# A change to a kernel

A Trainium2 kernel in raw Bass. Each change is traced through the code before it is run; then its result is given, and at the end why.

## The inputs

From the reference program:

~~~python
kernel_name = 'mk_prb_d2_jaxref_r8_c2f5c0'
~~~

The reference program's inputs, by name, type and shape:

~~~text
L0_attn_x: float32 [4, 512, 256]
L0_attn_wq: float32 [256, 256]
L0_attn_bq: float32 [256]
L0_attn_wk: float32 [256, 256]
L0_attn_bk: float32 [256]
L0_attn_wv: float32 [256, 256]
L0_attn_bv: float32 [256]
L0_attn_wo: float32 [256, 256]
L0_attn_bo: float32 [256]
L0_ffn_router_weight: float32 [32, 256]
L0_ffn_e_bias: float32 [32]
L0_ffn_Wg: float32 [32, 176, 256]
L0_ffn_Wu: float32 [32, 176, 256]
L0_ffn_Wd: float32 [32, 256, 176]
L0_ffn_sWg: float32 [352, 256]
L0_ffn_sWu: float32 [352, 256]
L0_ffn_sWd: float32 [256, 352]
L1_attn_Wq: float32 [16, 256]
L1_attn_Wk: float32 [16, 256]
L1_attn_Wog: float32 [256, 256]
L1_attn_Wig: float32 [256, 256]
L1_attn_g_weight: float32 [256]
L1_ffn_gate_weight: float32 [8, 256]
L1_ffn_gate_w: float32 [8, 176, 256]
L1_ffn_up_w: float32 [8, 176, 256]
L1_ffn_down_w: float32 [8, 256, 176]
L1_ffn_sh_gate_w: float32 [352, 256]
L1_ffn_sh_up_w: float32 [352, 256]
L1_ffn_sh_down_w: float32 [256, 352]
~~~

## The kernel

This version passes the check below. Parts that the changes do not touch are left out, as marked.

~~~python
from contextlib import ExitStack
import numpy as np
import concourse.bass as bass
from concourse import mybir
F32 = mybir.dt.float32
F32R = mybir.dt.float32r
ALU = mybir.AluOpType
ACT = mybir.ActivationFunctionType
AX_X = mybir.AxisListType.X
P = 128
D = 256
KD = D // P
BATCH, SEQ = 4, 512
T = BATCH * SEQ
BLK = 512
NBLK = T // BLK
NT = T // P
HEAD = 16
LN_EPS = 1e-5
E0, G0, F0 = 32, 8, 176
# ... lines 21 to 26 left out
KC0, KC1 = 2 * E0 + 1, 2 * E1 + 1
# ... lines 28 to 30 left out
C_ID, C_HEADS, C_CAUSAL, C_START, C_TRI = 0, P, 2 * P, 3 * P, 3 * P + SEQ
C_ALL = C_TRI + G0 * G0 + G1 * G1 + E1 * E1 + 2
C_EPS, C_TINY = C_ALL - 2, C_ALL - 1
C_HSEL = C_ALL
C_ALL += 2 * (D // HEAD)
TINY = 1e-8
V_BQ, V_BO, V_GW, V_ROUTE0 = 0, 2, 4, 6
# ... lines 38 to 49 stand in the diff
ROUTE_AT = LOGITS_AT + 1
# ... lines 51 to 57 stand in the diff
SW = D + D // HEAD
R_BKV, R_EB = 0, 2 * D
R_ALL = R_EB + E0
class Phase:
    def __init__(self, layer, half, first):
        self.layer, self.half, self.first = layer, half, first
        self.tiles = (TILES0, TILES1)[layer]
        self.kc = (KC0, KC1)[layer]
        self.pairs = (self.tiles - 1) // 2
        self.rest = self.tiles - 2 * self.pairs
        self.peel = {0: COMB0_AT // 4 + 1, 1: HALF_DONE // 4 + 1}.get(2 * layer + half, self.pairs)
        self.last = first + self.tiles
PHASES = []
# ... lines 71 to 76 left out
    half = int(ph.layer == 1)
# ... lines 78 to 80 left out
def build(nc, x_t, x_nat, w_attn, vecs, rows, consts, w_gla, moe0, moe1, expand0, expand1, out_t):
    with ExitStack() as ctx:
# ... lines 83 to 86 left out
        def f(ap):
            return ap.bitcast(F32)
        banks = ctx.enter_context(nc.psum_tensor("banks", [P, 8, BLK], F32))
        bank = [banks[:, i, :] for i in range(8)]
        x = sb("x", [P, KD, T])
        xn = sb("xn", [P, KD, T])
        xn_hi = sb("xn_hi", [P, KD, T], F32R)
        xn_lo = sb("xn_lo", [P, KD, T], F32R)
        square = sb("square", [P, 2, KD, BLK])
        std = sb("std", [P, 2, BLK])
        x_tok = x[:].rearrange("p k (c j d) -> p (k c) j d", c=2, d=D)
        turned = square[:].rearrange("p a k n -> p (a k n)").rearrange("p (q j d) -> p q j d", j=2, d=D)
        bn = sb("bn", [P, NT, 6])
        mean_var = sb("mean_var", [P, NT, 2])
        rstd = sb("rstd", [P, NT])
        cst = sb("cst", [P, C_ALL])
# ... lines 103 to 110 left out
        w_raw = sb("w_raw", [P, 2, 3 * D])
# ... lines 112 to 115 left out
        e_raw = sb("e_raw", [P, 2, P])
# ... lines 117 to 169 left out
        const_in = sem("const_in")
        small_in = sem("small_in")
        const_made = sem("const_made")
        raw_in = [sem(f"raw_in{b}") for b in range(2)]
        x_t_in = sem("x_t_in")
        token_tp = sem("token_tp")
        var_done = sem("var_done")
        std_done = sem("std_done")
        nat_normed = sem("nat_normed")
        norm_tp = sem("norm_tp")
        normed = sem("normed")
        norm_hi = sem("norm_hi")
        norm_lo = sem("norm_lo")
# ... lines 183 to 185 left out
        score_done = sem("score_done")
        comb_done = sem("comb_done")
        comb_tp = sem("comb_tp")
        comb_t_done = sem("comb_t_done")
# ... lines 190 to 197 left out
        q_biased = sem("q_biased")
# ... lines 199 to 204 left out
        state_masked = sem("state_masked")
# ... lines 206 to 208 left out
        attn_nat = sem("attn_nat")
# ... lines 210 to 213 left out
        attn_done = sem("attn_done")
# ... lines 215 to 217 left out
        gu_lo_done = sem("gu_lo_done")
        dn_hi_done = sem("dn_hi_done")
        dn_lo_done = sem("dn_lo_done")
# ... lines 221 to 229 left out
        acc_read = sem("acc_read")
# ... lines 231 to 234 left out
        tokens_out = sem("tokens_out")
# ... lines 236 to 266 left out
        def _(sp):
            def tokens_in(c):
                sp.dma_start(x_tok[:, c], x_nat[blk(c), :].rearrange("(j p) d -> p j d", p=P))\
                    .then_inc(x_in[c], 16)
            tokens_in(0)
            sp.dma_start(cst[:], consts).then_inc(const_in, 16)
            tokens_in(1)
            sp.dma_start(vec[:], vecs).then_inc(const_in, 16)
            sp.dma_start(row[:], rows.partition_broadcast(P)).then_inc(const_in, 16)
# ... lines 276 to 282 stand in the diff
                sp.dma_start(w_raw[:, n % 2, :], src[m]).then_inc(raw_in[n % 2], 16)
                sp.dma_start(e_raw[0:ph.kc, n % 2, :], sel[m]).then_inc(raw_in[n % 2], 16)
            for ph in PHASES:
                if ph.layer == 1 and ph.half == 0:
                    sp.wait_ge(attn_nat, NT)
                    sp.dma_start(w1_raw[:], w_gla).then_inc(small_in, 16)
                for m in range(2):
                    n = ph.first + m
                    if n >= 2:
                        sp.wait_ge(dn_lo_done, n - 1)
                        sp.wait_ge(gu_lo_done, n - 1)
                    load_tile(ph, n, m)
                with sp.Fori(0, (ph.tiles - 2) // 2) as i:
                    for j in range(2):
                        n = ph.first + 2 + j
                        sp.wait_ge(dn_lo_done, 2 * i + (n - 1))
                        sp.wait_ge(gu_lo_done, 2 * i + (n - 1))
                        src, sel = ((moe0, expand0), (moe1, expand1))[ph.layer]
                        b = n % 2
                        sp.dma_start(w_raw[:, b, :], src[bass.ds(2 * i + (2 + j), 1), :, :]
                                     .rearrange("a p n -> p (a n)")).then_inc(raw_in[b], 16)
                        sp.dma_start(e_raw[0:ph.kc, b, :], sel[bass.ds(2 * i + (2 + j), 1), :, :]
                                     .rearrange("a p n -> p (a n)")).then_inc(raw_in[b], 16)
                if ph.tiles % 2:
                    n = ph.last - 1
                    sp.wait_ge(dn_lo_done, n - 1)
                    sp.wait_ge(gu_lo_done, n - 1)
                    load_tile(ph, n, ph.tiles - 1)
            for half in range(2):
                for a in range(4):
                    kd, c = a // 2, 2 * half + a % 2
                    sp.wait_ge(acc_read, 8 + 4 * half + a + 1)
                    if half == 0:
                        sp.wait_ge(y_added, c + 1)
                    sp.dma_start(out_t[:, kd, blk(c)], x[:, kd, blk(c)]).then_inc(stored, 16)
            sp.wait_ge(stored, 16 * 8)
        @block.gpsimd
        def _(pool):
            nc.gpsimd.memset(mean_w[:], 1.0 / D)
            nc.gpsimd.memset(ones[:], 1.0)
            nc.gpsimd.memset(state[:], 0.0).then_inc(const_made, 1)
            nc.gpsimd.memset(f(kv_hi[:, :, 2 * D:2 * D + 2]), 1.0).then_inc(const_made, 1)
            nc.gpsimd.memset(f(kv_lo[:, :, 2 * D:2 * D + 2]), 0.0).then_inc(const_made, 1)
            nc.gpsimd.memset(f(zero[:]), 0.0).then_inc(const_made, 1)
# ... lines 327 to 330 left out
            for n, (hi, lo, raw) in enumerate(parts):
                nc.gpsimd.tensor_copy(hi, raw).then_inc(small_hi_done, 1)
                pool.wait_ge(small_hi_done, n + 1)
                nc.gpsimd.tensor_tensor(lo, raw, f(hi), ALU.subtract).then_inc(small_lo_done, 1)
# ... lines 335 to 338 left out
            def attention_parts(b):
                if b >= 1:
                    pool.wait_ge(state_mm, 2 * b)
                for t in range(4 * b, 4 * b + 4):
                    pool.wait_ge(kv_biased, t + 1)
                    v = (slice(None), t % 4, slice(D, 2 * D))
                    split(kv_hi[v], kv_lo[v], kv[v], value_hi_done, t + 1)
                k = (slice(None), slice(None), slice(0, D))
                pool.wait_ge(kv_full, b + 1)
                split(kv_hi[k], kv_lo[k], kv[k], kv_hi_done, b + 1).then_inc(kv_lo_done, 1)
                pool.wait_ge(q_full, b + 1)
# ... lines 350 to 355 stand in the diff
                pool.wait_ge(attn_hi_done, b + 1)
                nc.gpsimd.tensor_tensor(a_lo[:, :, b % 2, :], xn[:, :, blk(b)], f(a_hi[:, :, b % 2, :]),
                                        ALU.subtract).then_inc(attn_lo_done, 1)
            for b in range(BATCH):
                attention_parts(b)
                if b >= 1:
                    output_low(b - 1)
# ... lines 363 to 369 stand in the diff
                    pool.wait_ge(norm_hi, n)
                    nc.gpsimd.tensor_tensor(xn_lo[:, :, cols], xn[:, :, cols], f(xn_hi[:, :, cols]),
                                            ALU.subtract).then_inc(norm_lo, 1)
            pool.wait_ge(attn_nat, NT)
            for z in (q_bd[:], k_bd[:], e_bd[:], f(kq_hi[:]), f(kq_lo[:])):
                last = nc.gpsimd.memset(z, 0.0)
            last.then_inc(pool_chain, 1)
            norm_parts(0)
# ... lines 378 to 386 left out
            pool.wait_ge(pool_chain, 2 + BATCH)
            for b in range(BATCH):
                own = (slice(None), slice(None), slice(None), b, slice(32 * b, 32 * b + HEAD))
                nc.gpsimd.tensor_tensor(kq_lo[own], raw, f(kq_hi[own]), ALU.subtract).then_inc(small_lo_done, 1)
# ... lines 391 to 403 left out
            for c in range(NBLK + 1):
                if c < NBLK:
# ... lines 406 to 408 left out
                    nc.gpsimd.tensor_tensor(a_lo[:, :, c % 2, :], xn[:, :, blk(c)], f(a_hi[:, :, c % 2, :]),
                                            ALU.subtract).then_inc(o_lo_done, 1)
# ... lines 411 to 415 left out
        def _(pe):
# ... lines 417 to 420 left out
                return pe.matmul(out, wl[wsl], mh[msl], start=False, stop=stop, skip_group_check=True)
            XN = (xn_hi, xn_lo)
            W0, WO = (w0_hi, w0_lo), (wo_hi, wo_lo)
            KQ, OG = (kq_hi, kq_lo), (og_hi, og_lo)
# ... lines 425 to 432 stand in the diff
                                          x_tok[:, c, j, k * P:(k + 1) * P], cst[:, C_ID:C_ID + P])
                mm.then_inc(norm_tp, 1)
            def logits(tiles, to, n_e, v0):
                for t in tiles:
                    at = t % 8 * n_e
                    for k in range(KD):
                        mm = pe.matmul(to[:, at:at + P], xn[:, k, t * P:(t + 1) * P],
                                       vec[:, v0 + k * P:v0 + (k + 1) * P], start=k == 0, stop=k == 1)
# ... lines 441 to 474 stand in the diff
                mm.then_inc(kv_mm, 1)
            def query_product(b, m):
                if m == 0:
                    pe.wait_ge(kv_biased, 4 * b + 4)
                else:
                    pe.wait_ge(q_biased, 2 * b + 1)
                for k in range(KD):
                    mm = three(side, W0, (everything, k, slice(m * P, m * P + P)),
                               XN, (everything, k, blk(b)), k == 0, k == 1)
                mm.then_inc(q_mm, 1)
            def state_product(b, hb):
                pe.wait_ge(kv_lo_done, b + 1)
# ... lines 487 to 495 stand in the diff
                mm.then_inc(state_mm, 1)
            def ratio_product(t):
                b, j = t // 4, t % 4
                pe.wait_ge(state_lo_done, b + 1)
                pe.wait_ge(q_lo_done, b + 1)
                if j:
                    pe.wait_ge(attn_nat, t)
# ... lines 503 to 509 stand in the diff
                mm.then_inc(ratio_mm, 1)
            def attn_turn(b, k):
# ... lines 512 to 519 stand in the diff
                mm.then_inc(attn_tp, 1)
            def out_product(b, m, start):
                pe.wait_ge(attn_lo_done, b + 1)
                for k in range(KD):
                    mm = three(bank[4 + 2 * m + b % 2][:], WO, (everything, k, slice(m * P, m * P + P)),
                               (a_hi, a_lo), (everything, k, b % 2, everything), start and k == 0, False)
                mm.then_inc(projected, 1)
            def step0(n, end):
                b, m = n // FRAME, n % FRAME
                if b < BATCH and m < QUERY_AT:
# ... lines 530 to 535 stand in the diff
                    state_product(b, end)
                elif b >= 1 and m == TURN_AT:
                    attn_turn(b - 1, end)
                elif 2 <= b < BATCH and m == OUT_PARTS_AT:
                    out_product(b - 2, end, False)
                elif n == COMB0_AT:
                    pe.wait_ge(comb_done, 2)
                    if end == 0:
                        pe.wait_ge(attn_done, 2 * BATCH)
                    else:
                        pe.wait_ge(comb_t_done, 3)
                    combine_turn(2 + end, KC0, side)
            def turn_tokens(half, q):
                if q == 0:
                    pe.wait_ge(acc_read, 4 * (half + 1))
                    if half == 1:
                        pe.wait_ge(comb_t_done, NBLK + 2)
                else:
                    pe.wait_ge(tokens_out, QUARTERS * half + q)
                for j in range(2):
                    t = 8 * half + 2 * q + j
                    for k in range(KD):
                        mm = pe.transpose(side[:, j * D + k * P:j * D + (k + 1) * P],
# ... lines 559 to 565 stand in the diff
                else:
                    pe.wait_ge(normed, n)
                for k in range(KD):
                    for j in range(2):
                        mm = pe.transpose(side[:, (2 * k + j) * P:(2 * k + j + 1) * P],
# ... lines 571 to 577 stand in the diff
                else:
                    pe.wait_ge(gla_act, 1)
                for b in range(BATCH):
                    for k in range(KD):
                        mm = three(side[:], KQ, (everything, k, w, b, everything),
                                   XN, (everything, k, blk(b)), b == 0 and k == 0, b == 3 and k == 1)
                mm.then_inc(gla_kq_mm, 1)
            def combine1(half, s):
                c = 2 * half + s
                pe.wait_ge(comb_done, 3 + half)
                if s == 1:
                    pe.wait_ge(comb_t_done, NBLK + c)
# ... lines 590 to 592 left out
            def chunk_front(i):
                pe.wait_ge(chunk_in, i + 1)
                if i == 0:
                    pe.wait_ge(gla_ready, 1)
                    pe.wait_ge(comb_t_done, 2 * NBLK)
# ... lines 598 to 603 left out
                pe.transpose(side[:, D:D + P], e_bd[:, i].rearrange("p b s -> p (b s)"),
                             cst[:, C_ID:C_ID + P]).then_inc(v_tp, 1)
                pe.matmul(side[:, D + P:D + 2 * P], k_bd[:, i].rearrange("p b s -> p (b s)"),
                          q_bd[:, i].rearrange("p b s -> p (b s)"), start=True, stop=True).then_inc(sc_mm, 1)
            def chunk_back(i):
# ... lines 609 to 614 left out
                for m in range(KD):
# ... lines 616 to 618 left out
                    mm = pe.matmul(o, s_st[:, i % 2, m * P:(m + 1) * P],
                                   q_bd[:, i].rearrange("p b s -> p (b s)"), start=False, stop=True,
                                   skip_group_check=True)
                mm.then_inc(o_mm, 1)
            def mean_square(c):
# ... lines 624 to 626 left out
                for t in range(4 * c, 4 * c + 4):
                    j = t % 4
                    for k in range(KD):
                        mm = pe.matmul(side[:, t:t + P], square[:, c % 2, k, j * P:(j + 1) * P],
                                       mean_w[:], start=k == 0, stop=k == 1)
                mm.then_inc(ms_mm, 1)
# ... lines 633 to 639 left out
            def gate_product(c, m):
# ... lines 641 to 645 left out
                for k in range(KD):
                    three(side[:], OG, (everything, k, slice(D + m * P, D + m * P + P)),
                          XN, (everything, k, blk(c)), k == 0, False)
                for k in range(KD):
                    mm = three(side[:], OG, (everything, k, slice(m * P, m * P + P)),
# ... lines 651 to 662 stand in the diff
                elif half == 1 and KQ_AT <= n < KQ_AT + 2:
                    recurrence_product(n - KQ_AT)
                elif half == 1 and CHUNKS_AT <= n < MEAN_AT:
                    chunk_front(n - CHUNKS_AT)
                elif half == 1 and MEAN_AT <= n < OUT_AT:
                    mean_square(n - MEAN_AT)
                elif half == 1 and OUT_AT <= n < OUT_AT + 3 * NBLK:
# ... lines 670 to 677 left out
            def unit_front(ph, i, tb, ub, beside=False):
                par, s, u, tile = tb % 2, ub % 2, 4 * i + ub, 2 * i + tb
                toks = blk(2 * ph.half + s)
                pe.wait_ge(gu_lo_done, tile + 1)
                if needed(u):
                    pe.wait_ge(weighted, u)
                pe.matmul(bank[2][:], e_sel[0:ph.kc, par, :], comb_t[0:ph.kc, toks],
                          start=True, stop=True).then_inc(cw_mm, 1)
                if needed(u):
                    pe.wait_ge(silu_done, u)
                for k in range(KD):
                    mm = three(bank[0][:], (w_gu_hi, w_gu_lo), (everything, par, slice(k * P, k * P + P)),
                               XN, (everything, k, toks), k == 0, k == 1)
                mm.then_inc(gate_mm, 1)
                if beside:
                    step(ph, ub, 0)
                if needed(u):
                    pe.wait_ge(hid_done, u)
                for k in range(KD):
                    mm = three(bank[1][:], (w_gu_hi, w_gu_lo), (everything, par, slice(D + k * P, D + k * P + P)),
                               XN, (everything, k, toks), k == 0, k == 1)
                mm.then_inc(up_mm, 1)
            def unit_down(ph, i, tb, ub, last=False):
                par, s, u, tile = tb % 2, ub % 2, 4 * i + ub, 2 * i + tb
                pe.wait_ge(dn_lo_done, tile + 1)
                pe.wait_ge(h_lo_done, u + 1)
                for m in range(KD):
                    mm = three(bank[4 + 2 * m + s][:], (w_dn_hi, w_dn_lo), (everything, par, slice(m * P, m * P + P)),
                               (h_hi, h_lo), (everything, s, everything), False, last)
                mm.then_inc(down_mm, 1)
            def step(ph, u, end):
                n = aside(ph, u)
                if ph is PHASES[0]:
                    step0(u, end)
                elif end == 0:
# ... lines 713 to 715 left out
            def experts(ph, begin):
                t0 = ph.first
                def two_tiles(i, tb, ub, beside=False):
                    for j in range(4):
                        unit_front(ph, i, tb + (j + 1) // 2, ub + j + 1, beside)
# ... lines 721 to 727 stand in the diff
                    two_tiles(0, t0 + 2 * i, 2 * t0 + 4 * i, True)
                if ph.peel < ph.pairs:
                    with pe.Fori(ph.peel, ph.pairs) as i:
                        two_tiles(i, t0, 2 * t0)
                beside = ph.layer == 1
# ... lines 733 to 743 stand in the diff
            def begin_half1():
                for m in range(KD):
                    for s in range(2):
                        pe.wait_ge(acc_read, 2 * m + s + 1)
                        out_product(2 + s, m, True)
            def begin1(half):
                def go():
                    for a in range(4):
                        if half == 1:
                            pe.wait_ge(acc_read, 8 + a + 1)
# ... lines 754 to 768 stand in the diff
            def norm_std(c):
                act.wait_ge(var_done, c + 1)
                nc.scalar.activation(rstd[:, 4 * c:4 * c + 4], mean_var[:, 4 * c:4 * c + 4, 1], ACT.Sqrt,
                                     bias=cst[:, C_EPS:C_EPS + 1]).then_inc(std_done, 1)
            def norm_parts(c):
                act.wait_ge(norm_tp, c + 1)
                nc.scalar.copy(xn[:, :, blk(c)], banks[:, 4 + 2 * (c % 2):6 + 2 * (c % 2), :]).then_inc(normed, 1)
                act.wait_ge(normed, c + 1)
                nc.scalar.copy(xn_hi[:, :, blk(c)], xn[:, :, blk(c)]).then_inc(norm_hi, 1)
# ... lines 778 to 799 stand in the diff
                act.wait_ge(q_min, 2 * b + 2)
                nc.scalar.activation(q_exp, q_exp, ACT.Exp).then_inc(q_exped, 1)
            def attn_evac(b, k):
                act.wait_ge(attn_tp, 2 * b + k + 1)
                nc.scalar.copy(xn[:, k, blk(b)], side).then_inc(attn_done, 1)
            def attn_high(b):
                act.wait_ge(attn_done, 2 * b + 2)
                if b >= 2:
                    act.wait_ge(projected, 2 * (b - 1))
# ... lines 809 to 814 stand in the diff
                    attn_evac(b - 1, end)
                if n == COMB0_AT:
                    comb_copy(2 + end, 2 + end, KC0, side)
                if b >= 1 and m == OUT_PARTS_AT and end == 1:
                    attn_high(b - 1)
            def chunk_act(i):
# ... lines 821 to 823 left out
                nc.scalar.copy(v_nat[:, i % 2, :], side[:, 0:D])
                nc.scalar.copy(ke[:, i % 2, :], side[:, D:D + P]).then_inc(v_done, 1)
# ... lines 826 to 833 left out
            def o_square(c):
# ... lines 835 to 837 left out
                nc.scalar.activation(square[:, c % 2], xn[:, :, blk(c)], ACT.Square).then_inc(osq_done, 1)
            def o_high(c):
                if c >= 2:
                    act.wait_ge(go_mm, 2 * (c - 1))
                nc.scalar.copy(a_hi[:, :, c % 2, :], xn[:, :, blk(c)]).then_inc(o_hi_done, 1)
# ... lines 843 to 848 stand in the diff
                    nc.scalar.copy(turned[:, q], side.rearrange("p (j d) -> p j d", d=D)).then_inc(tokens_out, 1)
                elif n == STD_AT:
                    act.wait_ge(var_done, NBLK + half + 1)
                    nc.scalar.activation(rstd[:, tiles], mean_var[:, tiles, 1], ACT.Sqrt, bias=eps)\
# ... lines 853 to 859 stand in the diff
                    if half == 1:
                        act.wait_ge(gla_kq_mm, 1)
                        nc.scalar.activation(rec_q[:], side[:], ACT.Silu).then_inc(gla_act, 1)
                    act.wait_ge(score_done, 3 + half)
                    nc.scalar.activation(pick[:, tiles, 0:E1], score[:, tiles, 0:E1], ACT.Exp)\
                        .then_inc(softmax_exp, 1)
                elif COMB_AT <= n < HALF_DONE:
                    c = 2 * half + n - COMB_AT
                    comb_copy(c, NBLK + c, KC1, side)
                elif half == 1 and n == KQ_AT + 1:
                    act.wait_ge(gla_kq_mm, 2)
                    nc.scalar.activation(rec_k[:], side[:], ACT.Sigmoid).then_inc(gla_act, 1)
                    act.wait_ge(gla_act, 2)
                    nc.scalar.activation(std[:, 0, :], rec_k[:], ACT.Sigmoid, scale=-1.0).then_inc(gla_act, 1)
                elif half == 1 and CHUNKS_AT <= n < MEAN_AT:
                    chunk_act(n - CHUNKS_AT)
                elif half == 1 and n == OUT_AT - 1:
                    act.wait_ge(ms_mm, NBLK)
                    nc.scalar.activation(rstd[:], side[:, 0:NT], ACT.Sqrt, bias=eps).then_inc(rms_std, 1)
# ... lines 879 to 902 left out
            def split_gu(ph, i, tb):
                par = tb % 2
                act.wait_ge(raw_in[par], 32 * i + 32 * (tb // 2 + 1))
                if needed(4 * i + 2 * tb - 2):
                    act.wait_ge(up_mm, 4 * i + (2 * tb - 2))
                nc.scalar.copy(e_sel[0:ph.kc, par, :], e_raw[0:ph.kc, par, :]).then_inc(gu_hi_done, 1)
# ... lines 909 to 933 left out
            def experts(ph):
                t0 = ph.first
# ... lines 936 to 954 left out
        def _(dve):
            links = [0]
            def link(ins):
                links[0] += 1
                ins.then_inc(chain, 1)
                dve.wait_ge(chain, links[0])
# ... lines 961 to 963 left out
            def stats(tiles, tokens):
                for n, t in enumerate(tiles):
                    last = v.bn_stats(bn[:, t, :], tokens(n))
                link(last)
                for t in tiles:
                    last = v.bn_aggr(mean_var[:, t, :], bn[:, t, :])
                return last
            def normalise(tiles, tokens):
                for n, t in enumerate(tiles):
                    last = v.tensor_scalar(tokens(n), tokens(n), mean_var[:, t, 0:1], rstd[:, t:t + 1],
                                           ALU.subtract, ALU.mult)
                last.then_inc(nat_normed, 1)
            def norm_stats(c):
                dve.wait_ge(x_in[c], 16)
                stats(range(4 * c, 4 * c + 4), lambda j: x_tok[:, c, j, :]).then_inc(var_done, 1)
            def norm_apply(c):
                dve.wait_ge(std_done, c + 1)
                link(v.reciprocal(rstd[:, 4 * c:4 * c + 4], rstd[:, 4 * c:4 * c + 4]))
                normalise(range(4 * c, 4 * c + 4), lambda j: x_tok[:, c, j, :])
# ... lines 983 to 995 stand in the diff
                                ALU.subtract).then_inc(norm_lo, 1)
            def wide(nt, n):
                return tuple(c[:, 0:nt * n * n].rearrange("p (t a b) -> p t a b", t=nt, a=n) for c in compare)
# ... lines 999 to 1012 left out
            def combine_parts(tiles, w, n_e):
                link(v.tensor_copy(comb[:, tiles, 0:n_e].bitcast(F32R), w))
                v.tensor_tensor(comb[:, tiles, n_e:2 * n_e], w, comb[:, tiles, 0:n_e], ALU.subtract)
                v.memset(comb[:, tiles, 2 * n_e:2 * n_e + 1], 1.0).then_inc(comb_done, 1)
            def route0(half, piece):
                nt = NT // 2
                tiles = slice(nt * half, nt * half + nt)
                sc, pk, rp, gr, total = (t[:, tiles] for t in (score, pick, rep, group, tot))
                group_order = (gr, nt, G0, cst[:, C_TRI:C_TRI + G0 * G0])
                if piece == 0:
                    dve.wait_ge(score_done, half + 1)
# ... lines 1024 to 1076 left out
            def query_bias(b, m):
# ... lines 1078 to 1081 left out
                v.tensor_scalar(qf[:, m, :], side, vec[:, V_BQ + m:V_BQ + m + 1], None, ALU.add).then_inc(q_biased, 1)
                dve.wait_ge(q_biased, u + 1)
# ... lines 1084 to 1087 left out
            def mask_state(u):
# ... lines 1089 to 1095 left out
                v.tensor_scalar(state[:, hb, D:SW], cst[:, own:own + D // HEAD], side[:, D:D + 1], None,
                                ALU.mult).then_inc(state_masked, 1)
            def ratio(t):
# ... lines 1099 to 1104 left out
                v.tensor_tensor(a_nat[:, t % 4].rearrange("p (h e) -> p h e", h=nh),
                                side[:, 0:D].rearrange("p (h e) -> p h e", h=nh),
                                inv[:].unsqueeze(2).to_broadcast([P, nh, HEAD]), ALU.mult).then_inc(attn_nat, 1)
            def step0(n, end):
                b, m = n // FRAME, n % FRAME
                if b < BATCH and m < QUERY_AT:
                    kv_bias(4 * b + 2 * (m - KV_AT) + end)
                if b < BATCH and m == QUERY_AT:
                    query_bias(b, end)
                if b >= 1 and RATIO_AT <= m < RATIO_AT + 2:
                    ratio(4 * (b - 1) + 2 * (m - RATIO_AT) + end)
                if b < BATCH and m == EXP_AT and end == 1:
                    dve.wait_ge(kv_exped, b + 1)
                    elu_plus_one(kv[:, :, 0:D], kv_exp).then_inc(kv_full, 1)
                if b < BATCH and m == EXP_AT + 1 and end == 1:
                    dve.wait_ge(q_exped, b + 1)
# ... lines 1121 to 1126 stand in the diff
                nt = NT // 2
                tiles = slice(nt * half, nt * half + nt)
                w8, ex, total = score[:, tiles, 0:E1], pick[:, tiles, 0:E1], tot[:, tiles]
                two = ex.rearrange("p t (g e) -> p t g e", g=G1)
                gr, masked, sel = group[:, tiles, 0:G1], rep[:, tiles, 0:E1], rep[:, tiles, E1:2 * E1]
                t1 = C_TRI + G0 * G0
                group_order = (gr, nt, G1, cst[:, t1:t1 + G1 * G1])
                expert_order = (masked, nt, E1, cst[:, t1 + G1 * G1:t1 + G1 * G1 + E1 * E1])
                if n == LOGITS_AT:
                    dve.wait_ge(logits_done, NBLK + half + 1)
                    link(v.tensor_copy(w8, side[:, 0:nt * E1].rearrange("p (t e) -> p t e", e=E1)))
                    link(v.tensor_reduce(total[:, :, 0], w8, AX_X, ALU.max))
                    v.tensor_tensor(w8, w8, total.to_broadcast([P, nt, E1]), ALU.subtract).then_inc(score_done, 1)
# ... lines 1140 to 1160 left out
            def decays(part):
                decay, first = std[:, 0, :], std[:, 1, :]
# ... lines 1163 to 1207 left out
            def diagonal(c):
                if c >= 2:
                    dve.wait_ge(spread_mm, c - 1)
                for j in range(4):
                    last = v.tensor_scalar(std[:, c % 2, j * P:(j + 1) * P], cst[:, C_ID:C_ID + P],
                                           rstd[:, 4 * c + j:4 * c + j + 1], None, ALU.mult)
                last.then_inc(diag_done, 1)
            def output(c, part):
# ... lines 1216 to 1224 left out
                last = v.scalar_tensor_tensor(out=xn[:, m, blk(c)], in0=xn[:, m, blk(c)],
                                              scalar=vec[:, V_GW + m:V_GW + m + 1], in1=og_gate[:, m, :],
                                              op0=ALU.mult, op1=ALU.mult)
                if m == 1:
                    last.then_inc(y_done, 1)
            def step1(half, n):
# ... lines 1231 to 1240 stand in the diff
                    if n == STD_AT:
                        dve.wait_ge(std_done, NBLK + half + 1)
                        own = rstd[:, 8 * half:8 * half + 8]
                        link(v.reciprocal(own, own))
                    for q in range(2 * (n - STD_AT), 2 * (n - STD_AT) + 2):
                        t = 8 * half + 2 * q
                        normalise(range(t, t + 2), lambda j: turned[:, q, j, :])
# ... lines 1248 to 1272 left out
            def split_gu(i, tb):
# ... lines 1274 to 1277 left out
                v.tensor_tensor(w_gu_lo[:, par, :], w_raw[:, par, 0:2 * D], f(w_gu_hi[:, par, :]),
                                ALU.subtract).then_inc(gu_lo_done, 1)
            def split_dn(i, tb):
# ... lines 1281 to 1284 left out
                v.tensor_tensor(w_dn_lo[:, par, :], w_raw[:, par, 2 * D:3 * D], f(w_dn_hi[:, par, :]),
                                ALU.subtract).then_inc(dn_lo_done, 1)
# ... lines 1287 to 1307 left out
            def experts(ph):
                t0 = ph.first
# ... lines 1310 to 1397 left out
        "moe0": _feature_tiles(TILES0, *(a[f"L0_ffn_{n}"] for n in ("Wg", "Wu", "Wd", "sWg", "sWu", "sWd"))),
        "moe1": _feature_tiles(TILES1, *(a[f"L1_ffn_{n}"] for n in ("gate_w", "up_w", "down_w", "sh_gate_w",
                                                                  "sh_up_w", "sh_down_w"))),
# ... lines 1401 to 1413 left out
~~~

## The check

Each version is built for the chip and then run in the instruction-level simulator with its race detector on. The run must end, and the outputs must be finite and agree with the reference within bounds. A version can fail by a data race, a semaphore race, a deadlock, NaN or inf, wrong values, a read of memory that it has not written, or a refusal by the build. The simulator fills memory that was never written with NaN and refuses most reads of bytes that still belong to an earlier tile.

## Change 1, to the kernel above

~~~diff
--- before.py
+++ after.py
@@ -38,12 +38,14 @@
 V_ROUTE1 = V_ROUTE0 + KD * P
 V_ALL = V_ROUTE1 + KD * P
 FRAME = 8
-KV_AT, QUERY_AT, EXP_AT, STATE_AT = 0, 2, 3, 5
-RATIO_AT, TURN_AT, OUT_PARTS_AT = 3, 6, 7
+KV_AT, QUERY_AT, EXP_AT, STATE_AT = 0, 2, 3, 6
+RATIO_AT, TURN_AT, OUT_PARTS_AT = 3, 5, 7
 ROUTE0_AT = (7, 15, 23, 31, 32, 33, 34)
 COMB0_AT = BATCH * FRAME + FRAME - 1
+WIDTH0_AT, LOGITS0_AT = RATIO_AT, TURN_AT
+NORMS0 = 2 + 4
 QUARTERS = 4
-TOKENS_AT = 0
+TOKENS_AT = 1
 STD_AT = TOKENS_AT + QUARTERS
 WIDTH_AT = STD_AT + 1
 LOGITS_AT = WIDTH_AT + QUARTERS
@@ -51,7 +53,7 @@
 COMB_AT = ROUTE_AT + 6
 HALF_DONE = COMB_AT + 2
 KQ_AT = ROUTE_AT
-DECAY_AT = COMB_AT
+DECAY_AT = COMB_AT - 1
 CHUNKS_AT = DECAY_AT + 6
 MEAN_AT = CHUNKS_AT + SEQ // 32
 OUT_AT = MEAN_AT + NBLK
@@ -276,7 +278,7 @@
             for c in range(2, NBLK):
                 tokens_in(c)
             sp.dma_start(w0_raw[:], w_attn).then_inc(small_in, 16)
-            sp.wait_ge(norm_tp, NBLK)
+            sp.wait_ge(norm_tp, NORMS0)
             sp.dma_start(x[:], x_t).then_inc(x_t_in, 16)
             def load_tile(ph, n, m):
                 src, sel = ((moe0, expand0), (moe1, expand1))[ph.layer]
@@ -350,6 +352,12 @@
                 if b >= 1:
                     pool.wait_ge(ratio_mm, 4 * b)
                 split(q_hi[:], q_lo[:], qf[:], q_hi_done, b + 1).then_inc(q_lo_done, 1)
+                if b == 0:
+                    for q in range(QUARTERS):
+                        cols = slice((8 + 2 * q) * P, (8 + 2 * q + 2) * P)
+                        pool.wait_ge(norm_hi, 2 + q + 1)
+                        nc.gpsimd.tensor_tensor(xn_lo[:, :, cols], xn[:, :, cols], f(xn_hi[:, :, cols]),
+                                                ALU.subtract).then_inc(norm_lo, 1)
                 pool.wait_ge(state_masked, 2 * b + 2)
                 split(state_hi[:], state_lo[:], state[:], state_hi_done, b + 1).then_inc(state_lo_done, 1)
             def output_low(b):
@@ -363,7 +371,7 @@
             output_low(BATCH - 1)
             def norm_parts(half):
                 for q in range(QUARTERS):
-                    n = NBLK + QUARTERS * half + q + 1
+                    n = NORMS0 + QUARTERS * half + q + 1
                     cols = slice((8 * half + 2 * q) * P, (8 * half + 2 * q + 2) * P)
                     pool.wait_ge(normed, n)
                     nc.gpsimd.tensor_copy(xn_hi[:, :, cols], xn[:, :, cols]).then_inc(norm_hi, 1)
@@ -425,8 +433,6 @@
             everything = slice(None)
             def to_width(c):
                 pe.wait_ge(nat_normed, c + 1)
-                if c >= 2:
-                    pe.wait_ge(normed, c - 1)
                 for k in range(KD):
                     for j in range(4):
                         mm = pe.transpose(bank[4 + 2 * (c % 2) + k][:, j * P:(j + 1) * P],
@@ -441,34 +447,40 @@
                 mm.then_inc(logits_done, 1)
             def logits0(c):
                 pe.wait_ge(normed, c + 1)
-                logits(range(4 * c, 4 * c + 4), bank[2 + c // 2], E0, V_ROUTE0)
+                logits(range(4 * c, 4 * c + 4), bank[2], E0, V_ROUTE0)
             def combine_turn(c, kc, to):
                 for j in range(4):
                     mm = pe.transpose(to[0:kc, j * P:(j + 1) * P], comb[:, 4 * c + j, 0:kc], cst[:, C_ID:C_ID + P])
                 mm.then_inc(comb_tp, 1)
             pe.wait_ge(const_in, 48)
-            for c in range(NBLK):
+            for c in range(2):
                 to_width(c)
-                if c >= 1:
-                    logits0(c - 1)
-            logits0(NBLK - 1)
+            for c in range(2):
+                logits0(c)
             pe.wait_ge(comb_done, 1)
             for c in range(2):
                 combine_turn(c, KC0, bank[c])
             side = bank[3]
+            def turn_width0(q):
+                pe.wait_ge(nat_normed, 2 + q + 1)
+                if q == 0:
+                    pe.wait_ge(q_biased, 2)
+                else:
+                    pe.wait_ge(norm_hi, 2 + q)
+                for k in range(KD):
+                    for j in range(2):
+                        t = 8 + 2 * q + j
+                        mm = pe.transpose(side[:, (2 * k + j) * P:(2 * k + j + 1) * P],
+                                          x_tok[:, t // 4, t % 4, k * P:(k + 1) * P], cst[:, C_ID:C_ID + P])
+                mm.then_inc(norm_tp, 1)
             def kv_product(t):
                 b = t // 4
-                pe.wait_ge(norm_lo, b + 1)
+                pe.wait_ge(norm_lo, b + 1 if b < 2 else NORMS0)
                 pe.wait_ge(small_lo_done, 3)
-                if t == 0:
-                    pe.wait_ge(score_done, 2)
-                    pe.wait_ge(const_made, 4)
-                elif t % 4:
+                if t % 4:
                     pe.wait_ge(kv_biased, t)
-                elif b == 1:
-                    pe.wait_ge(state_masked, 2)
-                else:
-                    pe.wait_ge(attn_done, 2 * (b - 1))
+                elif b >= 1:
+                    pe.wait_ge(state_masked, 2 * b)
                 for k in range(KD):
                     mm = three(side, XN, (everything, k, slice(t * P, t * P + P)),
                                W0, (everything, k, slice(D, 3 * D)), k == 0, k == 1)
@@ -487,9 +499,10 @@
                 if hb == 1:
                     pe.wait_ge(state_masked, 2 * b + 1)
                 elif b == 0:
-                    pe.wait_ge(q_biased, 2)
-                else:
-                    pe.wait_ge(attn_nat, 4 * b)
+                    pe.wait_ge(const_made, 4)
+                    pe.wait_ge(score_done, 2)
+                else:
+                    pe.wait_ge(attn_done, 2 * b)
                 for j in range(4):
                     mm = three(side[:, 0:D + 2], (kv_hi, kv_lo), (everything, j, slice(hb * P, hb * P + P)),
                                (kv_hi, kv_lo), (everything, j, slice(D, 2 * D + 2)), j == 0, j == 3)
@@ -503,7 +516,7 @@
                 elif b + 1 < BATCH:
                     pe.wait_ge(q_biased, 2 * (b + 1) + 2)
                 else:
-                    pe.wait_ge(attn_done, 2 * b)
+                    pe.wait_ge(state_masked, 2 * BATCH)
                 for hb in range(2):
                     mm = three(side[:, 0:SW], (q_hi, q_lo), (everything, hb, slice(j * P, j * P + P)),
                                (state_hi, state_lo), (everything, hb, everything), hb == 0, hb == 1)
@@ -512,8 +525,6 @@
                 pe.wait_ge(attn_nat, 4 * b + 4)
                 if k == 1:
                     pe.wait_ge(attn_done, 2 * b + 1)
-                elif b + 1 < BATCH:
-                    pe.wait_ge(state_masked, 2 * (b + 1) + 2)
                 for j in range(4):
                     mm = pe.transpose(side[:, j * P:(j + 1) * P], a_nat[:, j, k * P:(k + 1) * P],
                                       cst[:, C_ID:C_ID + P])
@@ -530,6 +541,11 @@
                     kv_product(4 * b + 2 * (m - KV_AT) + end)
                 elif b < BATCH and m == QUERY_AT:
                     query_product(b, end)
+                elif b == 0 and WIDTH0_AT <= m < WIDTH0_AT + 2:
+                    turn_width0(2 * (m - WIDTH0_AT) + end)
+                elif b == 0 and m == LOGITS0_AT:
+                    pe.wait_ge(normed, NORMS0)
+                    logits(range(8 + 4 * end, 12 + 4 * end), side, E0, V_ROUTE0)
                 elif b >= 1 and RATIO_AT <= m < RATIO_AT + 2:
                     ratio_product(4 * (b - 1) + 2 * (m - RATIO_AT) + end)
                 elif b < BATCH and m == STATE_AT:
@@ -559,7 +575,7 @@
                                           x[:, k, t * P:(t + 1) * P], cst[:, C_ID:C_ID + P])
                 mm.then_inc(token_tp, 1)
             def turn_width(half, q):
-                n = NBLK + QUARTERS * half + q
+                n = NORMS0 + QUARTERS * half + q
                 pe.wait_ge(nat_normed, n + 1)
                 if q == 0:
                     pe.wait_ge(tokens_out, QUARTERS * (half + 1))
@@ -571,7 +587,7 @@
                                           turned[:, q, j, k * P:(k + 1) * P], cst[:, C_ID:C_ID + P])
                 mm.then_inc(norm_tp, 1)
             def recurrence_product(w):
-                pe.wait_ge(norm_lo, NBLK + 2 * QUARTERS)
+                pe.wait_ge(norm_lo, NORMS0 + 2 * QUARTERS)
                 pe.wait_ge(small_lo_done, 4 + BATCH)
                 if w == 0:
                     pe.wait_ge(score_done, 4)
@@ -651,12 +667,12 @@
                                (a_hi, a_lo), (everything, k, c % 2, everything), False, k == 1)
                 mm.then_inc(go_mm, 1)
             def step1(half, n):
-                if n < STD_AT:
+                if TOKENS_AT <= n < STD_AT:
                     turn_tokens(half, n - TOKENS_AT)
                 elif WIDTH_AT <= n < LOGITS_AT:
                     turn_width(half, n - WIDTH_AT)
                 elif n == LOGITS_AT:
-                    pe.wait_ge(normed, NBLK + QUARTERS * (half + 1))
+                    pe.wait_ge(normed, NORMS0 + QUARTERS * (half + 1))
                     logits(range(8 * half, 8 * half + 8), side, E1, V_ROUTE1)
                 elif COMB_AT <= n < HALF_DONE:
                     combine1(half, n - COMB_AT)
@@ -721,7 +737,6 @@
                         unit_down(ph, i, tb + j // 2, ub + j)
                         if beside:
                             step(ph, ub + j + 1, 1)
-                unit_front(ph, 0, t0, 2 * t0, True)
                 begin()
                 step(ph, 2 * t0, 1)
                 for i in range(ph.peel):
@@ -733,11 +748,21 @@
                 for u in range(2 * (t0 + 2 * ph.pairs), 2 * ph.last):
                     if u + 1 < 2 * ph.last:
                         unit_front(ph, 0, (u + 1) // 2, u + 1, beside)
+                    elif ph is not PHASES[-1]:
+                        first_front(PHASES[PHASES.index(ph) + 1])
                     unit_down(ph, 0, u // 2, u, last=u // 2 == ph.last - 1)
                     if beside and u + 1 < 2 * ph.last:
                         step(ph, u + 1, 1)
+            def first_front(ph):
+                if ph.layer == 0:
+                    pe.wait_ge(norm_lo, (2, NORMS0)[ph.half])
+                else:
+                    pe.wait_ge(norm_lo, NORMS0 + QUARTERS * (ph.half + 1))
+                pe.wait_ge(comb_t_done, NBLK * ph.layer + 2 * ph.half + 2)
+                unit_front(ph, 0, ph.first, 2 * ph.first, True)
             def begin_half0():
                 pe.wait_ge(const_made, 4)
+                pe.wait_ge(normed, 2)
                 for a in range(4):
                     pe.matmul(bank[4 + a][:], zero[:], xn_hi[:, 0, blk(0)], start=True, stop=False,
                               skip_group_check=True)
@@ -754,15 +779,10 @@
                         pe.matmul(bank[4 + a][:], zero[:], xn_hi[:, 0, blk(0)], start=True, stop=False,
                                   skip_group_check=True)
                 return go
-            pe.wait_ge(norm_lo, 2)
-            pe.wait_ge(comb_t_done, 2)
-            pe.wait_ge(normed, NBLK)
+            first_front(PHASES[0])
             experts(PHASES[0], begin_half0)
-            pe.wait_ge(comb_t_done, NBLK)
             experts(PHASES[1], begin_half1)
             for half in range(2):
-                pe.wait_ge(norm_lo, NBLK + QUARTERS * (half + 1))
-                pe.wait_ge(comb_t_done, NBLK + 2 * (half + 1))
                 experts(PHASES[2 + half], begin1(half))
         @block.scalar
         def _(act):
@@ -778,22 +798,29 @@
             def norm():
                 norm_std(0)
                 norm_std(1)
-                for c in range(NBLK):
-                    norm_parts(c)
-                    if c + 2 < NBLK:
-                        norm_std(c + 2)
-            act.wait_ge(const_in, 48)
+                norm_parts(0)
+                norm_parts(1)
+                norm_std(2)
+                norm_std(3)
             norm()
-            for half in range(2):
+            def scores(half, source):
                 act.wait_ge(logits_done, 2 * half + 2)
                 nc.scalar.activation(score[:, 8 * half:8 * half + 8].rearrange("p t e -> p (t e)"),
-                                     bank[2 + half][:, 0:8 * E0], ACT.Sigmoid).then_inc(score_done, 1)
+                                     source[:, 0:8 * E0], ACT.Sigmoid).then_inc(score_done, 1)
+            scores(0, bank[2])
             def comb_copy(c, n, kc, source):
                 act.wait_ge(comb_tp, n + 1)
                 nc.scalar.copy(comb_t[0:kc, blk(c)], source[0:kc, :]).then_inc(comb_t_done, 1)
             for c in range(2):
                 comb_copy(c, c, KC0, bank[c])
             side = bank[3]
+            def norm_quarter(q):
+                n = 2 + q + 1
+                cols = slice((8 + 2 * q) * P, (8 + 2 * q + 2) * P)
+                act.wait_ge(norm_tp, n)
+                nc.scalar.copy(xn[:, :, cols], side.rearrange("p (k n) -> p k n", k=KD)).then_inc(normed, 1)
+                act.wait_ge(normed, n)
+                nc.scalar.copy(xn_hi[:, :, cols], xn[:, :, cols]).then_inc(norm_hi, 1)
             def exponentials(b):
                 act.wait_ge(kv_min, 4 * b + 4)
                 nc.scalar.activation(kv_exp, kv_exp, ACT.Exp).then_inc(kv_exped, 1)
@@ -809,6 +836,10 @@
                 nc.scalar.copy(a_hi[:, :, b % 2, :], xn[:, :, blk(b)]).then_inc(attn_hi_done, 1)
             def step0(n, end):
                 b, m = n // FRAME, n % FRAME
+                if b == 0 and WIDTH0_AT <= m < WIDTH0_AT + 2:
+                    norm_quarter(2 * (m - WIDTH0_AT) + end)
+                if b == 0 and m == LOGITS0_AT and end == 1:
+                    scores(1, side)
                 if b < BATCH and m == EXP_AT and end == 0:
                     exponentials(b)
                 if b >= 1 and m == TURN_AT:
@@ -843,6 +874,8 @@
             def step1(half, n):
                 eps = cst[:, C_EPS:C_EPS + 1]
                 tiles = slice(8 * half, 8 * half + 8)
+                if n < TOKENS_AT:
+                    return
                 if n < STD_AT:
                     q = n - TOKENS_AT
                     act.wait_ge(token_tp, QUARTERS * half + q + 1)
@@ -853,7 +886,7 @@
                         .then_inc(std_done, 1)
                 elif n < LOGITS_AT:
                     q = n - WIDTH_AT
-                    act.wait_ge(norm_tp, NBLK + QUARTERS * half + q + 1)
+                    act.wait_ge(norm_tp, NORMS0 + QUARTERS * half + q + 1)
                     nc.scalar.copy(xn[:, :, (8 * half + 2 * q) * P:(8 * half + 2 * q + 2) * P],
                                    side.rearrange("p (k n) -> p k n", k=KD)).then_inc(normed, 1)
                 elif n == ROUTE_AT:
@@ -983,13 +1016,17 @@
             def norm():
                 norm_stats(0)
                 norm_stats(1)
-                for c in range(NBLK):
-                    norm_apply(c)
-                    if c >= 1:
-                        norm_low(c - 1)
-                    if c + 2 < NBLK:
-                        norm_stats(c + 2)
-                norm_low(NBLK - 1)
+                norm_apply(0)
+                norm_apply(1)
+                norm_stats(2)
+                norm_low(0)
+                norm_stats(3)
+                norm_low(1)
+                dve.wait_ge(std_done, NBLK)
+                link(v.reciprocal(rstd[:, 8:NT], rstd[:, 8:NT]))
+            def norm_quarter(q):
+                t = 8 + 2 * q
+                normalise(range(t, t + 2), lambda j: x_tok[:, (t + j) // 4, (t + j) % 4, :])
             def norm_low(c):
                 dve.wait_ge(norm_hi, c + 1)
                 v.tensor_tensor(xn_lo[:, :, blk(c)], xn[:, :, blk(c)], f(xn_hi[:, :, blk(c)]),
@@ -1121,6 +1158,9 @@
                     elu_plus_one(qf[:], q_exp).then_inc(q_full, 1)
                 if b < BATCH and m == STATE_AT:
                     mask_state(2 * b + end)
+                if 1 <= n <= 2 and end == 1:
+                    norm_quarter(2 * n - 2)
+                    norm_quarter(2 * n - 1)
                 if n in ROUTE0_AT and end == 1:
                     route0(1, ROUTE0_AT.index(n))
             def route1(half, n):
@@ -1231,10 +1271,11 @@
                 if half == 1 and CHUNKS_AT <= n < MEAN_AT:
                     chunk_scores(n - CHUNKS_AT)
             def step1_end(half, n):
-                if n < STD_AT:
-                    t = 8 * half + 2 * n
-                    dve.wait_ge(tokens_out, QUARTERS * half + n + 1)
-                    last = stats(range(t, t + 2), lambda j: turned[:, n, j, :])
+                if TOKENS_AT <= n < STD_AT:
+                    q = n - TOKENS_AT
+                    t = 8 * half + 2 * q
+                    dve.wait_ge(tokens_out, QUARTERS * half + q + 1)
+                    last = stats(range(t, t + 2), lambda j: turned[:, q, j, :])
                     if n == STD_AT - 1:
                         last.then_inc(var_done, 1)
                 if STD_AT <= n < STD_AT + 2:
~~~

### Trace

1. The diff in order, without judgement.
- Constants: STATE_AT 6, TURN_AT 5, new WIDTH0_AT=3, LOGITS0_AT=5, NORMS0=6; TOKENS_AT 1, DECAY_AT now COMB_AT - 1.
- SP: the wait before the `x` load changes from `norm_tp >= 4` to `norm_tp >= NORMS0`.
- Pool: four quarter subtractions into `xn_lo` (tokens 1024..2047), incrementing `norm_lo`; later `normed` counts are rebased.
- PE prologue: only chunks 0 and 1 are transposed into banks 4..7, and both logits go to bank 2.
- PE `turn_width0`: four quarter transposes into `side` (bank 3).
- PE kv, state, ratio and turn waits are reordered; `step0` gets the quarters and late logits.
- PE `step1` and `recurrence_product`: rebased.
- PE experts: the opening `unit_front` leaves `experts` and becomes `first_front`, called before the first phase and at the tail of each phase but the last.
- ACT: `act.wait_ge(const_in, 48)` is removed; `scores`, `norm_quarter` and the step changes are added.
- DVE: `norm` shortened, `norm_quarter` added, `step1_end` re-indexed.

2. Bank 2 first. `logits0(0)` and `logits0(1)` write tiles 0..7 at column offsets 0, 32, ..., 224, each 128 wide, so the last column is 351 of 512. The later tiles overwrite the surplus columns of the earlier ones. Does `first_front` overwrite bank 2 before ACT reads it? It waits `comb_t_done >= 2`; ACT issues `comb_copy` after `scores(0, bank[2])`, and the combine depends on `score_done`. The read is finished by then through that dependency.

3. Bank 3, b=0. Trips m=0,1 do kv tiles 0..3, m=2 does two query halves, m=3,4 do quarters 0..3, m=5 logits, m=6 state. Quarter 0 waits `q_biased >= 2`, quarters 1..3 wait `norm_hi >= 3, 4, 5`, each after ACT has copied the previous quarter out. The logits wait `normed >= 6`, so quarter 3 has left the bank. State half 0 waits `score_done >= 2`, which is ACT's `scores(1, side)`. For b=1, kv tile 4 waits `state_masked >= 2`; for b=3, tile 12 waits 6. The bank is handed over at each of these.

4. Does moving TURN before STATE leave a gap? For b=1..3, the ratio products of batch b-1 run at m=3,4, the turn at m=5 waits `attn_nat >= 4(b-1)+4`, and state half 0 waits `attn_done >= 2b`. At frame 4, ratio tile 12 waits `state_masked >= 8`. Closed by those counts.

5. Shared counters. `norm_lo` receives 1 and 2 from DVE and 3..6 from Pool. Can Pool reach 3 before DVE's 2? Quarter 0 can only exist after PE has passed `first_front`'s `pe.wait_ge(norm_lo, 2)`, so the order holds. `norm_tp` is incremented by PE alone: two in the prologue, then four by `turn_width0`, total 6 = NORMS0. `nat_normed` is likewise 2 plus 4. The constant is right, but when 6 is reached still has to be placed.

6. ACT start. `norm_std(0)` waits `var_done >= 1` and reads `bias=cst[:, C_EPS:C_EPS + 1]`. Who orders that read after the `cst` DMA? The removed line did, and no printed ACT line replaces it. `norm_stats(0)` on DVE waits only `x_in[0] >= 16`, which says nothing of `const_in`. The Trainium skill's DMA page says DMAs are not ordered even on one queue; only the full completion count shows that data landed. The DVE call site of `norm()` is left out, so a `const_in` wait there cannot be excluded. On the printed lines this is a data race candidate.

7. SP order against the first unit. SP runs `tokens_in`, constants, weights, then `sp.wait_ge(norm_tp, NORMS0)`, then the `x` DMA, and only afterwards `for ph in PHASES` with `load_tile(ph, 0, 0)`. Those are the lines that increment `raw_in[0]` for tile 0. Can `norm_tp` reach 6 without them?

8. PE by hand: `to_width(0)` and `to_width(1)` make `norm_tp` = 2. Then logits, combines, and `first_front(PHASES[0])`: its `norm_lo >= 2` and `comb_t_done >= 2` can be met. Next comes `unit_front(ph, 0, 0, 0, True)` with tile = 0, whose first wait is `pe.wait_ge(gu_lo_done, 1)`. The remaining four `norm_tp` increments are in `turn_width0`, reached only from `step0` at n=3 and n=4, after this wait.

9. `gu_lo_done` comes from DVE `split_gu`, subtracting `w_gu_hi` from `w_raw`; ACT's part starts with `act.wait_ge(raw_in[par], 32 * i + 32 * (tb // 2 + 1))`, that is `raw_in[0] >= 32`. The two increments of 16 belong to SP's tile 0 loads. SP is held at `norm_tp >= 6` with the value at 2. The cycle is SP on PE's `norm_tp`, PE on `gu_lo_done`, the splits on `raw_in[0]`, and that on SP. Before the change the value 4 was reached entirely in the PE prologue, which needs no expert tile. No printed line opens the cycle.

10. Remaining places. `x` is overwritten only after `norm_tp >= 6`, hence after all `x_tok` reads by PE. `step1_end` with q = n-1 spans 0..3 and ACT returns for n=0, matching PE's range. `first_front` for phase 1 asks `comb_t_done >= 4`; for layer 1 it asks 6 and 8 with `norm_lo` 10 and 14. Those match the former conditions. None is reached once PE stops.

11. Weighing: the SP/PE cycle holds on every schedule and rests wholly on printed lines. The missing `const_in` wait on ACT occurs earlier in time, but depends on an omitted DVE call site and is ranked as possible. The forecast is that the run stops with SP at `norm_tp >= 6` and PE at `gu_lo_done >= 1`; a reported race on `cst` is the main alternative.

Verdict before the run: it deadlocks (chance of passing: 3 in 100).

### Result

The version failed with a data race.

~~~text
RaceCondition: Single-core race (core 0)
READ(cst) without proper synchronization with prior op WRITE(cst) that updates const_in to 16, but this READ only waited on const_in >= 0. The prior op is SDMA packets on HWDGE queue of SP (qSPDynamicHW) engines 0,1,2,3,4,5,6,7,8,9,10,11,12,13,14,15 (#1 on engine 0).
Prior Instruction I-53 :  SP DMACopy out=[dt.float32@cst_set:[[1074, 128], [1, 1074]]] in=[dt.float32@in_consts_set:[[1074, 128], [1, 1074]]] queue=qSPDynamicHW mode=Copy oob_is_err=True cce_op=AluOpType.bypass single_packet=False ant_dge_precooked=True  update:S[const_in]+=16
Current Instruction I-5060 : ACT Activation wait:S[var_done]>=1 out=[dt.float32@rstd_set:[[16, 128], [1, 4]]] in=[dt.float32@mean_var_set+1:[[32, 128], [2, 4]], dt.float32@cst_set+1040:[[1074, 128], [1, 1]], 1, 0] func=ActivationFunctionType.Sqrt  update:S[std_done]++1
~~~

## Trying a fix

Step 6 found it: I-5060, ACT's Sqrt, reads `cst` having waited only for `var_done`, while I-53 updates `const_in`. A repair can restore ACT's wait for all three loads, 48. The cycle of steps 7 to 9 also needs mending: `x` must load after tiles 0 to 3.

~~~diff
--- before.py
+++ after.py
@@ -279,6 +279,4 @@
                 tokens_in(c)
             sp.dma_start(w0_raw[:], w_attn).then_inc(small_in, 16)
-            sp.wait_ge(norm_tp, NORMS0)
-            sp.dma_start(x[:], x_t).then_inc(x_t_in, 16)
             def load_tile(ph, n, m):
                 src, sel = ((moe0, expand0), (moe1, expand1))[ph.layer]
@@ -289,5 +287,6 @@
                     sp.wait_ge(attn_nat, NT)
                     sp.dma_start(w1_raw[:], w_gla).then_inc(small_in, 16)
-                for m in range(2):
+                ahead = 4 if ph is PHASES[0] else 2
+                for m in range(ahead):
                     n = ph.first + m
                     if n >= 2:
@@ -295,5 +294,8 @@
                         sp.wait_ge(gu_lo_done, n - 1)
                     load_tile(ph, n, m)
-                with sp.Fori(0, (ph.tiles - 2) // 2) as i:
+                if ph is PHASES[0]:
+                    sp.wait_ge(norm_tp, NORMS0)
+                    sp.dma_start(x[:], x_t).then_inc(x_t_in, 16)
+                with sp.Fori((ahead - 2) // 2, (ph.tiles - 2) // 2) as i:
                     for j in range(2):
                         n = ph.first + 2 + j
@@ -803,4 +805,5 @@
                 norm_std(2)
                 norm_std(3)
+            act.wait_ge(const_in, 48)
             norm()
             def scores(half, source):
~~~

The ACT wait orders the `cst` read. Quarter 3 is turned at unit 4, tile 2, which no longer needs `x` loaded; tiles 2 and 3 keep their waits, and the loop starts at 1. The `x` load still follows `norm_tp >= 6`. The main risk is in left-out lines: an early `x_t_in` wait, or DVE or ACT splitting a phase's first tile only after the earlier phase's accumulators, would deadlock. Chance of passing: 62 in 100.

The patched version failed with a data race.

~~~text
PsumBankConflict: PSUM bank conflict (core 0): DVE READ(banks) and the earlier PE WRITE(banks) both use PSUM bank 4, partitions 0-31, and nothing orders them: the earlier instruction is PE instruction #4142 and engine DVE is only synchronized with PE instructions through #4141. Two engines may not access one 2048-byte PSUM bank within the same 32-partition quadrant at the same time, reads included and whether or not their bytes overlap (here partitions 0-127 on PE and 0-127 on DVE): the bank is one single-ported RAM per partition and the hardware does not arbitrate. On trn2 the NEFF runs to completion and NRT reports TRAINIUM_NC_ERROR_TYPE_PSUM_COLLISION (NRT_EXEC_COMPLETED_WITH_ERR, code 1004), a colliding read can return corrupted data and a colliding Activation or DVE write is mostly dropped; measured for every pairing of a PE write, an Activation read or write and a DVE read or write in one block, clean across quadrants and across banks. Order the two with a semaphore wait, or put them on different banks. (neuron-cc's scheduler fences such pairs, in a pass concourse does not run;
~~~

### A second try, on top of the first

The `cst` race is gone, and a fault it hid now shows. DVE reads bank 4 while PE #4142 writes it, DVE being ordered only through #4141. The message is cut and names neither instruction; likely #4142 is the zero matmul of `begin1(0)`, and the read is DVE's end-of-phase accumulation. `begin1` waits on `acc_read` only for `half == 1`. Before, the first front of `PHASES[2]` likely ran `turn_tokens(1, 0)`, whose `acc_read >= 8` came before the zeros. `TOKENS_AT = 1` moved that wait behind `begin()`, so step 10 missed this. The zeros for `half == 0` need counts 5 to 8, as `half == 1` has 9 to 12. `begin_half1` has its own waits, so `begin1` is the place, and `TOKENS_AT` can stay.

~~~diff
--- before.py
+++ after.py
@@ -777,6 +777,5 @@
                 def go():
                     for a in range(4):
-                        if half == 1:
-                            pe.wait_ge(acc_read, 8 + a + 1)
+                        pe.wait_ge(acc_read, 4 + 4 * half + a + 1)
                         pe.matmul(bank[4 + a][:], zero[:], xn_hi[:, 0, blk(0)], start=True, stop=False,
                                   skip_group_check=True)
~~~

Each zero matmul now follows the DVE read of its bank: counts 5 to 8 for the third phase, and the unchanged 9 to 12 for the fourth. The last `unit_down` of the phase precedes the wait, so its accumulation does not depend on it, and no cycle appears on the printed lines. The remaining risk is another ordering that the shifted steps or the earlier fronts removed in left-out lines, such as the reuse of `square`. Chance of passing: 77 in 100.

The patched version passed the check.

The run confirms that both reported conflicts are cured, though not on a chip. No run tested the `x` hunks alone or reported the cycle. Tiles 0 to 2 would be enough, against "must load after tiles 0 to 3": `step0` with n = 4 turns the last quarter, in unit 4 of tile 2. That is a guess, as is #4142's identity. SP holds tile 4's loads until `norm_tp >= 6`. One `acc_read >= 8` ahead of `begin1(0)` would also serve.

## Why change 1 failed

The Trainium skill's DMA page says that data has landed only at the full completion count, and that sharing a queue does not order a later DMA after an earlier one's writes. ACT's own wait had protected the read; `x_in[0]` speaks for another transfer. A chip could take a stale epsilon.

The Trainium skill's PSUM page bars two engines from one bank and quadrant at once, and a zero that lands before DVE's read would lose the sum, so PE may zero an accumulator only after DVE has read it. Step 0's token turn likely supplied that order before the change.

The trace in hindsight. Step 6 found the first reported pair. It left it as a "data race candidate" because a `const_in` wait on DVE "cannot be excluded". Step 11 then put it below the cycle as "possible", and that ranking is what failed.

The printed code pointed the other way. The diff removes ACT's only printed wait on `const_in` ahead of a direct read of `cst`, `norm_stats` itself reads nothing from `cst`, and no hunk adds such a wait on DVE.

Step 11 also noted that the read "occurs earlier in time". ACT's first Sqrt needs only `x_in[0]` and the statistics, while PE stalls at `gu_lo_done >= 1` after transposes, logits and combines. A later deadlock cannot be the first failure.

Steps 7 to 9 agree with the printed code, though no run reported that cycle. Step 11's "rests wholly on printed lines" is too strong: any waits of DVE's `split_gu`, which would tie `gu_lo_done` to `raw_in[0]`, are in left-out lines. Step 5's counts also hold.

The bank conflict escaped step 10. It compared the conditions of `first_front`, but no step asked which wait had come before the zero matmuls of `begin1(0)` until `TOKENS_AT` moved. The patched version supplies that wait there.

To carry over. When a change removes a wait on a load semaphore from one engine, find that engine's first read of the loaded buffer and show which remaining wait carries the DMA's full count. If a deadlock is also found, compare which of the two the run reaches first. When a step is moved later, ask which work had relied on the waits inside it.
